# A change to a kernel

A Trainium2 kernel in Tile. Each change is traced through the code before it is run; then its result is given, and at the end why.

## The inputs

From the reference program:

~~~python
kernel_name = 'mk_seq_preln_d2_jaxref_r4_0e266a'
~~~

The reference program's inputs, by name, type and shape:

~~~text
L0_attn_x: float32 [1, 4096, 256]
L0_attn_Wk: float32 [64, 256]
L0_attn_Wv: float32 [64, 256]
L0_attn_Wq: float32 [64, 256]
L0_attn_fast_alpha: float32 []
L0_attn_slow_alpha: float32 []
L0_attn_nm_w1: float32 [128, 64]
L0_attn_nm_b1: float32 [128]
L0_attn_nm_w2: float32 [64, 128]
L0_attn_nm_b2: float32 [64]
L0_attn_ir_w1: float32 [64, 256]
L0_attn_ir_b1: float32 [64]
L0_attn_ir_w2: float32 [1, 64]
L0_attn_ir_b2: float32 [1]
L0_attn_pw: float32 [3, 256]
L0_attn_Wo: float32 [256, 64]
L0_attn_norm_w: float32 [64]
L0_ffn_w_router: float32 [256, 8]
L0_ffn_w1: float32 [8, 256, 1024]
L0_ffn_b1: float32 [8, 1024]
L0_ffn_w2: float32 [8, 1024, 256]
L0_ffn_b2: float32 [8, 256]
L1_attn_time_decay: float32 [256]
L1_attn_time_first: float32 [256]
L1_attn_W_tm: float32 [256, 768]
L1_attn_g1: float32 [256]
L1_attn_b1: float32 [256]
L1_attn_tmk: float32 [1, 1, 256]
L1_attn_tmv: float32 [1, 1, 256]
L1_attn_tmr: float32 [1, 1, 256]
L1_attn_W_cm: float32 [256, 1024]
L1_attn_W_cp: float32 [1024, 256]
L1_attn_g2: float32 [256]
L1_attn_b2: float32 [256]
L1_attn_cmk: float32 [1, 1, 256]
L1_attn_cmr: float32 [1, 1, 256]
L1_ffn_w1_w: float32 [1024, 256]
L1_ffn_w1_s: float32 [1024]
L1_ffn_w2_w: float32 [1024, 256]
L1_ffn_w2_s: float32 [1024]
L1_ffn_h1_w: float32 [1024, 1024]
L1_ffn_h1_s: float32 [1024]
L1_ffn_h2_w: float32 [1024, 1024]
L1_ffn_h2_s: float32 [1024]
L1_ffn_w3_w: float32 [256, 1024]
L1_ffn_w3_s: float32 [256]
~~~

## The kernel

This version passes the check below. Parts that the changes do not touch are left out, as marked.

~~~python
from contextlib import ExitStack
import concourse.bass as bass
import concourse.tile as tile
from concourse import mybir
from concourse.masks import make_identity
from concourse._compat import with_exitstack
F32 = mybir.dt.float32
I32 = mybir.dt.int32
F32R = mybir.dt.float32r
AF = mybir.ActivationFunctionType
ALU = mybir.AluOpType
AX = mybir.AxisListType
P = 128
S = 4096
D = 256
# ... lines 16 to 30 left out
for _name, _w in [
    ("alpha", 2), ("ir_b1", 1), ("ir_b2", 1), ("nm_b1", 1), ("nm_b2", 1), ("norm_w", 1),
    ("b1e", NE * FF // P), ("wd", 2), ("wu", 2), ("g1", 2), ("b1", 2), ("g2", 2), ("b2", 2),
    ("tm", 6), ("cmk", 2), ("cmr", 2), ("s1", 8), ("s2", 8), ("sh1", 8), ("sh2", 8), ("s3", D),
# ... lines 35 to 39 left out
def mk_seq_kernel(ctx: ExitStack, tc: tile.TileContext, a: dict, out: bass.AP):
# ... lines 41 to 69 left out
        o, _ = _COLS[name]
        return vec[:rows, o + i : o + i + 1]
    def cols(name):
        o, w = _COLS[name]
        return vec[:, o : o + w]
# ... lines 75 to 84 left out
    for o, nm in ((0, "WkT"), (DS, "WqT"), (2 * DS, "WvT"), (3 * DS, "pwT")):
# ... lines 86 to 90 left out
    for o, nm in ((0, "WvT"), (DS, "ir_w1T")):
# ... lines 92 to 95 left out
    o, _ = _COLS["ir_b1"]
# ... lines 97 to 112 left out
    def bcast(ap, shape):
        return ap.to_broadcast(shape)
    class Plan:
        def __init__(self, steps=()):
            self.steps = list(steps)
        def at(self, time, rank, step):
            self.steps.append((time, rank, len(self.steps), step))
        def run(self):
            for _, _, _, step in sorted(self.steps, key=lambda s: s[:3]):
                step()
    MIX, OUT, FEED, REST = range(4)
# ... lines 124 to 150 left out
    NF = FF // P
    a1 = ctx_a.enter_context(tc.tile_pool(name="a1", bufs=1))
    a2 = ctx_a.enter_context(tc.tile_pool(name="a2", bufs=2))
    al = cols("alpha")
# ... lines 155 to 164 left out
    with tc.tile_pool(name="pow", bufs=1) as tmp:
# ... lines 166 to 170 left out
        first = tmp.tile([P, P + 1], F32, name="first")
        nc.gpsimd.memset(first, 0.0)
        nc.gpsimd.memset(first[:, 0:1], 1.0)
        for f in range(2):
# ... lines 175 to 187 left out
            nc.vector.tensor_tensor_scan(pw, ab, first, 0.0, ALU.mult, ALU.add)
# ... lines 189 to 195 left out
    before = ac.tile([P, NE, NE], F32, name="before")
# ... lines 197 to 221 left out
    for r in range(2 * NE * S // (8 * P)):
        d, r = (xe_d, ys_d)[r * 8 * P // (NE * S)], r % (NE * S // (8 * P))
        nc.sync.dma_start(
            out=d[r * 8 * P : (r + 1) * 8 * P, :].rearrange("(p r) d -> p r d", r=8),
            in_=bcast(zero.unsqueeze(1), [P, 8, D]),
# ... lines 227 to 258 left out
        base=0, channel_multiplier=-1,
# ... lines 260 to 270 left out
    memory = {"ns": None, "n": 0}
    def moments(b, z, key, i):
# ... lines 273 to 277 left out
    def root(out, x, scale, eps):
        nc.vector.tensor_scalar(out, x, scale, eps, ALU.mult, ALU.add)
# ... lines 280 to 292 left out
    def project(b):
        z = zs[b]
        y = {}
        def mom(i):
            moments(b, y, "ln0", i)
        def roots():
            y["rs"] = a2.tile([P, NT], F32, tag="ln0_rs", name=f"ln0_rs_{b}")
            root(y["rs"], y["mv"][:, :, 1], 1.0, LN_EPS)
        def norm(i):
# ... lines 302 to 304 left out
        def flip(c):
            flipped(y, c, f"xnT_{b}")
        def keep(c):
# ... lines 308 to 359 left out
        def gates():
# ... lines 361 to 364 left out
            nc.vector.tensor_tensor(kd, us, bcast(ndec.unsqueeze(1), [P, NT, 2]), ALU.mult)
# ... lines 366 to 375 left out
        def keys():
            kq = z["KQ"] = KQ[b % 2]
            nc.vector.tensor_tensor(
                kq[:, :, 0, :], y["kq"][:, :, 0, :], bcast(y["rn"][:, :, 0:1], [P, NT, DS]),
                ALU.mult,
            )
        def queries():
            nc.vector.tensor_tensor(
                z["KQ"][:, :, 2:, :], bcast(y["kq"][:, :, 1:2, :], [P, NT, 2, DS]),
                bcast(y["rn"][:, :, 1:2].unsqueeze(3), [P, NT, 2, DS]), ALU.mult,
            )
        def ends():
            z["ke"] = a2.tile([P, NT, 2, DS], F32, tag="ke", name=f"ke_{b}", bufs=3)
            nc.vector.tensor_tensor(
                z["ke"], bcast(z["KQ"][:, :, 0:1, :], [P, NT, 2, DS]),
                bcast(kend.unsqueeze(1).unsqueeze(3), [P, NT, 2, DS]), ALU.mult,
            )
        def starts():
            ly = z["LY"] = a2.tile([P, NT, 2, 2, P], F32, tag="LY0", name=f"LY0_{b}")
            nc.vector.tensor_tensor(
                ly[:, :, :, 1, :DS], bcast(z["KQ"][:, :, 0:1, :], [P, NT, 2, DS]),
                bcast(y["kd"].unsqueeze(3), [P, NT, 2, DS]), ALU.mult,
            )
        def values():
            nc.vector.tensor_tensor(
                z["LY"][:, :, :, 1, DS:], bcast(z["v"].unsqueeze(2), [P, NT, 2, DS]),
                bcast(z["us"].unsqueeze(3), [P, NT, 2, DS]), ALU.mult,
            )
        def logits():
# ... lines 405 to 408 left out
            nc.vector.tensor_tensor(z["pr"], lg, bcast(mx.unsqueeze(2), [P, NT, 3]), ALU.subtract)
        def exps():
            nc.scalar.activation(z["pr"], z["pr"], AF.Exp)
        def shares():
# ... lines 413 to 416 left out
            nc.vector.tensor_tensor(pr, pr, bcast(sm.unsqueeze(2), [P, NT, 3]), ALU.mult)
            z["cr"] = a2.tile([P, NT, 2], F32, tag="cr", name=f"cr_{b}", bufs=4)
            nc.vector.tensor_tensor(
                z["cr"], pr[:, :, 0:2], bcast(al.unsqueeze(1), [P, NT, 2]), ALU.mult
            )
        def overlaps():
# ... lines 423 to 427 left out
            nc.vector.tensor_tensor(
                cw, z["pr"][:, :, 0:2], bcast(oma.unsqueeze(1), [P, NT, 2]), ALU.mult
            )
            nc.vector.tensor_tensor(cw, cw, bcast(qd.unsqueeze(2), [P, NT, 2]), ALU.mult)
        for t, rank, fn in (
            *((-42 + i / 2, REST, lambda i=i: mom(i)) for i in range(NT)), (-40.5, REST, roots),
            *((-38 + i / 2, REST, lambda i=i: norm(i)) for i in range(NT)),
            (-34, MIX, lambda: flip(0)), (-33.5, REST, lambda: keep(0)),
            (-33, MIX, lambda: flip(1)), (-32.5, REST, lambda: keep(1)),
            (-31, MIX, lambda: tokens_(0)), (-30.5, REST, lambda: keep_tokens(0)),
            (-30, MIX, lambda: tokens_(1)), (-29.5, REST, lambda: keep_tokens(1)),
            (-29, MIX, features), (-29, REST, squares), (-28.5, REST, keep_values),
            (-28, REST, gelus), (-27.25, REST, keep_gate),
            (-27.5, REST, norms), (-27, REST, logits), (-25, REST, keys), (-24, REST, queries),
            (-26, MIX, target1), (-25.5, REST, keep_target1), (-25, MIX, importance),
            (-24.5, REST, gates), (-24, MIX, target2), (-23.5, REST, keep_target2),
# ... lines 444 to 446 left out
        ):
            plan.at(4 * PACE * b + t, rank, fn)
    def factors(b, i):
# ... lines 450 to 452 left out
        def flip():
# ... lines 454 to 459 left out
        def keep():
# ... lines 461 to 471 left out
        def lower():
# ... lines 473 to 478 left out
            nc.vector.tensor_tensor(y["G"], bcast(y["pg"][:, 1:2, :], [P, 2, P]), cmask, ALU.mult)
# ... lines 480 to 559 left out
        for t, rank, fn in (
            (-13, MIX, flip), (-12.75, OUT, keep), (-12.5, OUT, decayed), (-9, MIX, gram),
            (-8.75, OUT, lower), (-6, MIX, lambda: turn(0)), (-5.75, OUT, lambda: keep_turn(0)),
            (26, MIX, flip_d), (26.25, OUT, keep_d), (31, MIX, write), (31.25, OUT, keep_write),
            (33, MIX, carry), (33.25, OUT, keep_carry), (34, MIX, read),
        ):
            plan.at(PACE * (NT * b + i) + t, rank, fn)
        for j in range(7):
            t = PACE * (NT * b + i) + 4 * j
            for f in range(2):
                plan.at(t + f / 2, FEED, lambda j=j, f=f: factor(j, f))
            plan.at(t + 1, OUT, lambda j=j: keep_factor(j))
            if j < 5:
                plan.at(t + 2.5, MIX, lambda j=j: turn(j + 1))
                plan.at(t + 2.75, OUT, lambda j=j: keep_turn(j + 1))
    def finish(b):
# ... lines 576 to 583 left out
        def scaled():
            y["o2"] = a1.tile([P, NT, 2, DS], F32, tag="o2", name=f"o2_{b}")
            nc.vector.tensor_tensor(
                y["o2"], z["pP"], bcast(z["cr"].unsqueeze(3), [P, NT, 2, DS]), ALU.mult
# ... lines 588 to 594 left out
        def spread():
            y["ub"] = a1.tile([P, NT, DS], F32, tag="ub", name=f"ub_{b}")
            nc.scalar.copy(y["ub"], bcast(y["er"].unsqueeze(2), [P, NT, DS]))
# ... lines 598 to 601 left out
        def updates():
            y["d0"] = a1.tile([DS, TB], F32, tag="d0", name=f"d0_{b}")
            nc.scalar.activation(y["d0"], y["pu"], AF.Identity, scale=-0.1, bias=one[:DS])
            y["d1"] = a1.tile([DS, TB], F32, tag="d1", name=f"d1_{b}")
            nc.vector.scalar_tensor_tensor(y["d1"], y["pu"], 0.1, z["nuT"], ALU.mult, ALU.mult)
        def neural():
            ns = z["ns"] = a2.tile([DS, TB], F32, tag="ns", name=f"ns_{b}")
            last = memory["ns"]
            nc.vector.tensor_tensor_scan(
                ns, y["d0"], y["d1"], 0.0 if last is None else last[:, TB - 1 : TB],
# ... lines 612 to 614 left out
        def reads():
            w2 = a1.tile([P, NT, 2, DS], F32, tag="w2", name=f"w2_{b}")
            nc.vector.tensor_tensor(
                w2, z["W"], bcast(z["cw"].unsqueeze(3), [P, NT, 2, DS]), ALU.mult
# ... lines 619 to 630 left out
        def add_neural():
            on = y["on"] = a1.tile([P, NT, DS], F32, tag="on", name=f"on_{b}")
            nc.vector.tensor_tensor(
                on, y["pn"], bcast(z["pr"][:, :, 2:3], [P, NT, DS]), ALU.mult
# ... lines 635 to 642 left out
        def norm_o():
            nc.vector.tensor_tensor(
                y["o"], y["o"], bcast(y["rm"].unsqueeze(2), [P, NT, DS]), ALU.mult
            )
        def flip_o():
            y["po"] = psb([DS, TB], f"po_{b}")
            for i in range(NT):
                nc.tensor.transpose(y["po"][:, i * P : (i + 1) * P], y["o"][:, i, :], ident)
        def keep_o():
            y["oT"] = a1.tile([DS, TB], F32, tag="oT", name=f"oT_{b}")
            nc.scalar.activation(
                y["oT"], y["po"], AF.Identity, scale=col("norm_w", rows=DS)
# ... lines 655 to 666 left out
        for t, rank, fn in (
            (56, REST, errors), (56.5, REST, offsets), (57, REST, squares), (57.5, REST, scaled),
            (59.5, REST, surprise), (61.5, REST, spread), (60.5, REST, reads), (61.5, REST, reads2),
            (63, MIX, flip_u), (63.5, REST, updates),
            (65, REST, neural), (68, MIX, flip_n), (68.5, REST, add_neural), (70, REST, squares_o),
            (71, REST, roots_o), (73, REST, norm_o), (75, MIX, flip_o), (75.5, REST, keep_o),
            (77, MIX, lambda: out_(0)), (77.5, REST, lambda: add_out(0)),
            (78, MIX, lambda: out_(1)), (78.5, REST, lambda: add_out(1)),
        ):
            plan.at(4 * PACE * b + t, rank, fn)
    def route(b):
# ... lines 678 to 680 left out
        def mom(i):
            moments(b, y, "ln1", i)
# ... lines 683 to 686 left out
        def roots():
            y["rs"] = a2.tile([P, NT], F32, tag="ln1_rs", name=f"ln1_rs_{b}")
            root(y["rs"], y["mv"][:, :, 1], 1.0, LN_EPS)
        def norm(i):
# ... lines 691 to 693 left out
        def flip(c):
            flipped(y, c, f"xr_{b}")
        def keep(c):
# ... lines 697 to 707 left out
        def below():
# ... lines 709 to 711 left out
            nc.vector.tensor_tensor(
                y["pr"], y["pl"], bcast(mx.unsqueeze(2), [P, NT, NE]), ALU.subtract
# ... lines 714 to 716 left out
        def probs():
# ... lines 718 to 721 left out
            nc.vector.tensor_tensor(pr, pr, bcast(sm.unsqueeze(2), [P, NT, NE]), ALU.mult)
            y["pj"], y["pi"] = bcast(pr.unsqueeze(2), sh), bcast(pr.unsqueeze(3), sh)
        def equal():
            y["eq"] = a1.tile(sh, F32, tag="eq", name=f"eq_{b}")
            nc.vector.tensor_tensor(y["eq"], y["pj"], y["pi"], ALU.is_equal)
            nc.vector.tensor_tensor(y["eq"], y["eq"], bcast(before.unsqueeze(1), sh), ALU.mult)
# ... lines 728 to 745 left out
        def places():
# ... lines 747 to 752 left out
            nc.vector.tensor_tensor(
                sp, sel[:, :, bs, :], bcast(pos.unsqueeze(1), [P, 2, NT, NE]), ALU.mult
# ... lines 755 to 773 left out
            after = a2.tile([P, 2 * NT], F32, tag="after", name=f"after_{b}")
# ... lines 775 to 782 left out
        def entries():
            sn = [P, NSLOT, 2 * NT]
            y["en"] = a1.tile(sn, F32, tag="en", name=f"en_{b}")
            nc.vector.tensor_tensor(
                y["en"], bcast(y["nr"].unsqueeze(1), sn), bcast(sid.unsqueeze(2), sn), ALU.is_equal
            )
            nc.vector.tensor_tensor(
                y["en"], y["en"],
                bcast(y["sf"].rearrange("p q i -> p (q i)").unsqueeze(1), sn), ALU.mult,
# ... lines 792 to 806 left out
        def gates():
            sg = a2.tile([P, 2, NT, NE], F32, tag="sp", name=f"sg_{b}")
            nc.vector.tensor_tensor(
                sg, sel[:, :, bs, :], bcast(y["pr"].unsqueeze(1), [P, 2, NT, NE]), ALU.mult
            )
            nc.vector.tensor_reduce(gate[:, :, bs], sg, AX.X, ALU.add)
        for t, rank, fn in (
            *((i / 2, REST, lambda i=i: mom(i)) for i in range(NT)), (1.5, REST, roots),
            *((3.5 + i / 2, REST, lambda i=i: norm(i)) for i in range(NT)),
            (6, MIX, lambda: flip(0)), (6.5, REST, lambda: keep(0)),
            (7, MIX, lambda: flip(1)), (7.5, REST, lambda: keep(1)),
            (9, MIX, logits), (9.5, REST, below), (12, REST, exps), (14, REST, probs),
            (15, REST, equal), (16, REST, ranks), (17, REST, chosen), (19, MIX, counts),
            (19.5, REST, places), (20.5, REST, lambda: sends(0)), (21.5, REST, lambda: sends(1)),
            (20.5, REST, firsts), (22, MIX, count_firsts), (22.5, REST, numbers), (23.5, REST, entries),
            (24.5, REST, table), (25, REST, gates),
        ):
            plan.at(4 * PACE * b + (ROUTE if b < NB - 1 else LAST) + t, rank, fn)
    def full_slots():
        y = {}
        def pick():
            sh, n = [P, NFULL, NE * NFULL], NE * NFULL
            full = a1.tile([P, NE, NFULL], F32, tag="full", name="full")
            nc.vector.tensor_tensor(full, bcast(run.unsqueeze(2), [P, NE, NFULL]), offs, ALU.subtract)
            nc.vector.tensor_scalar(full, full, float(SL), None, ALU.is_ge)
            full = full.rearrange("p e j -> p (e j)")
            rank = a1.tile([P, n], F32, tag="frank", name="frank")
            nc.vector.tensor_tensor_scan(rank, ones[:, :n], full, 0.0, ALU.mult, ALU.add)
            nc.vector.tensor_tensor(rank, rank, full, ALU.mult)
            at = a1.tile(sh, F32, tag="fat", name="fat")
            nc.vector.tensor_tensor(
                at, bcast(rank.unsqueeze(1), sh), bcast(sid[:, 1 : NFULL + 1].unsqueeze(2), sh),
                ALU.is_equal,
            )
            nc.vector.tensor_tensor(
                at, at, bcast(offs.rearrange("p e j -> p (e j)").unsqueeze(1), sh), ALU.mult
# ... lines 843 to 847 left out
            nc.vector.tensor_tensor(
                ge, bcast(y["off"][0:1].unsqueeze(2), [1, NFULL, NE]),
                bcast(ebase[0:1].unsqueeze(1), [1, NFULL, NE]), ALU.is_ge,
# ... lines 851 to 878 left out
        for t, rank, fn in (
            (25.2, REST, pick), (25.3, MIX, turn), (26, REST, marks), (26.5, MIX, before_),
            (27, REST, without),
        ):
            plan.at(4 * PACE * FULL + ROUTE + t, rank, fn)
    def gelu(out, x, bias):
        nc.scalar.activation(out, x, AF.Gelu_apprx_tanh, bias=bias)
    def full_slot(k, ups, downs):
        z = {}
        def tokens():
            z["e"] = nc.values_load(expk[0:1, k : k + 1], engines=[on.SP], min_val=0, max_val=NE - 1)
            z["row"] = nc.values_load(
                offk[0:1, k : k + 1], engines=[on.SP], min_val=0, max_val=NE * S - SL
            )
            if k < 2:
                if k == 0:
                    early["xg"] = a1.tile([P, NT, D], F32, tag="xn", name="xg_f")
                z["xg"] = early["xg"][:, NS2 * k : NS2 * (k + 1), :]
            else:
                z["xg"] = a1.tile([P, NS2, D], F32, tag=("vh", "hn")[k - 2], name=f"xg_f{k}")
            nc.sync.dma_start(
                out=z["xg"], in_=xe_d[bass.ds(z["row"], SL), :].rearrange("(i p) d -> p i d", p=P)
            )
        def fetch():
            z["w1"] = a2.tile([P, 2, FF], F32, tag="LY0", name=f"w1_f{k}")
            nc.sync.dma_start(
                out=z["w1"], in_=a["w1"][bass.ds(z["e"], 1)].rearrange("e (c p) h -> p (e c) h", p=P)
            )
            z["b1"] = me.tile([P, NF], F32, tag="b1", name=f"b1_f{k}", bufs=2)
            nc.sync.dma_start(out=z["b1"], in_=a["vecs"][:, bass.ds(z["e"] * NF + OB1, NF)])
            z["b2"] = me.tile([P, D], F32, tag="b2", name=f"b2_f{k}", bufs=2)
            nc.sync.dma_start(
                out=z["b2"], in_=a["b2"][bass.ds(z["e"], 1), :].to_broadcast([P, D])
            )
# ... lines 913 to 918 left out
        def flip():
# ... lines 920 to 925 left out
        def keep():
# ... lines 927 to 951 left out
        def store():
# ... lines 953 to 955 left out
        plan.at(FULL_AT, REST, tokens)
        if k == 0:
            plan.at(FULL_AT + 0.1, REST, fetch)
            plan.at(FULL_AT + 0.2, REST, fetch2)
        plan.at(ups[0] - 2, MIX, flip)
        plan.at(ups[0] - 1.5, OUT, keep)
        du, dd = (ups[1] - ups[0]) / NF, (downs[1] - downs[0]) / NF
        for h in range(NF):
            plan.at(ups[0] + du * h, FEED, lambda h=h: up(h))
            plan.at(ups[0] + du * (h + 1), OUT, lambda h=h: keep_up(h))
        for i in range(NS2):
            for q in range(NF // 2):
                plan.at(downs[0] + dd * (4 * i + q), FEED, lambda i=i, q=q: down(i, q))
            plan.at(downs[0] + dd * (4 * i + 4), OUT, lambda i=i: add(i))
        plan.at(downs[1] + 0.1, REST, store)
        return fetch, fetch2
    def table_end():
# ... lines 973 to 976 left out
        po = psb([1, NREST], "po_t")
        nc.tensor.matmul(po, ones[:, 0:1], slots[:, :NREST], start=True, stop=True)
        off = a1.tile([1, NREST], F32, tag="toff", name="off")
        nc.vector.tensor_copy(off, po)
# ... lines 981 to 983 left out
        nc.vector.tensor_tensor(
            ge, bcast(off.unsqueeze(2), sn), bcast(ebase[0:1].unsqueeze(1), sn), ALU.is_ge
# ... lines 986 to 993 left out
    NREST = NSLOT - NFULL
# ... lines 995 to 997 left out
    at = (
        ((END - 25, END - 17), (END - 17, END - 5)), ((END - 5, END + 3), (END + 3, END + 12.5)),
        ((END + 13, END + 21), (END + 21, END + 29)), ((END + 29, END + 37), (END + 37, END + 45)),
    )
# ... lines 1002 to 1020 left out
    FFW = (
        ("w1r", "w1T", 2, FF), ("w2r", "w2T", 2, FF), ("h1r", "h1T", NF, FF), ("h2r", "h2T", NF, FF),
        ("w3r", "w3T", NF, D),
    )
    CH = 1024
    flag = moe_c.tile([P, 1], F32, name="flag")
    flagi = moe_c.tile([1, 1], I32, name="flagi")
    FFP = [(nm, src, j, CH // n, n) for nm, src, k, n in FFW for j in range(0, k, CH // n)]
    odd = mt.tile([P, len(FFP)], F32, name="odd", bufs=1)
    def ff_check(plan, time, q):
        nm, src, j, kc, n = FFP[q]
        z = {}
        def load():
            z["t"] = mt.tile([P, kc, n], F32, tag="fft", name=f"fft_{q}", bufs=1)
            nc.sync.dma_start(
                out=z["t"], in_=a[src][j * P : (j + kc) * P, :].rearrange("(c p) n -> p c n", p=P)
            )
        def differences():
            r = mt.tile([P, kc, n], F32R, tag="ffr", name=f"ffr_{q}", bufs=1)
            nc.vector.tensor_copy(r, z["t"])
            nc.vector.tensor_tensor(z["t"], z["t"], r.bitcast(F32), ALU.not_equal)
            nc.vector.tensor_reduce(
                odd[:, q : q + 1], z["t"].rearrange("p c n -> p (c n)"), AX.X, ALU.max
            )
        for k, step in ((0, load), (9.5, differences)):
            plan.at(time + k, REST, step)
    def ff_flag():
        nc.vector.tensor_reduce(flag, odd, AX.X, ALU.max)
        pfl = psc([1, P], "pfl")
        nc.tensor.transpose(pfl, flag, ident)
        nc.vector.tensor_reduce(flag[0:1, :], pfl, AX.X, ALU.max)
        nc.vector.tensor_copy(flagi, flag[0:1, :])
    w_tm = rw.tile([P, 2, 3 * D], F32, name="w_tm")
# ... lines 1054 to 1060 stand in the diff
        turn, t = t // TURN, t % TURN
        for (t0, at0), (t1, at1) in zip(AMONG, AMONG[1:]):
            if t0 <= t < t1:
                return 13 * SLOT + 3 * SLOT * turn + at0 + (at1 - at0) * (t - t0) / (t1 - t0)
    def experts(slots, last):
        plan = Plan()
        s0 = slots[0]
        def slot(s):
            z = {}
            def fetch():
                e = nc.values_load(expi[0:1, s : s + 1], engines=[on.SP], min_val=0, max_val=NE - 1)
                z["row"] = nc.values_load(
                    offi[0:1, s : s + 1], engines=[on.Pool], min_val=0, max_val=NE * S - SL
                )
                z["xg"] = mt.tile([P, NS2, D], F32, tag="xg", name=f"xg_{s}", bufs=3)
                nc.gpsimd.dma_start(
                    out=z["xg"],
                    in_=xe_d[bass.ds(z["row"], SL), :].rearrange("(i p) d -> p i d", p=P),
                )
                z["w1"] = mw.tile([P, 2, FF], F32, tag="w1", name=f"w1_{s}")
                nc.sync.dma_start(
                    out=z["w1"], in_=a["w1"][bass.ds(e, 1)].rearrange("e (c p) h -> p (e c) h", p=P)
                )
                z["b1"] = mw.tile([P, NF], F32, tag="b1", name=f"b1_{s}", bufs=3)
                nc.sync.dma_start(out=z["b1"], in_=a["vecs"][:, bass.ds(e * NF + OB1, NF)])
                z["e"] = e
                z["b2"] = mw.tile([P, D], F32, tag="b2", name=f"b2_{s}", bufs=3)
                nc.sync.dma_start(out=z["b2"], in_=a["b2"][bass.ds(e, 1), :].to_broadcast([P, D]))
            def fetch2():
                z["w2"] = mw.tile([P, NF, D], F32, tag="w2", name=f"w2_{s}")
                nc.sync.dma_start(
                    out=z["w2"],
                    in_=a["w2"][bass.ds(z["e"], 1)].rearrange("e (c p) n -> p (e c) n", p=P),
                )
            def flip():
# ... lines 1096 to 1102 left out
            def keep():
# ... lines 1104 to 1128 left out
            def store():
# ... lines 1130 to 1133 left out
            plan.at(base - SLOT - NF + 0.5 if s > s0 + 1 else s - s0 - 20, REST, fetch)
            plan.at(base - 0.1 if s > s0 + 1 else s - s0 - 20, REST, fetch2)
            plan.at(base - NF + 0.5, MIX, flip)
            plan.at(base - NF + 1, OUT, keep)
            for h in range(NF):
                plan.at(base + h, FEED, lambda h=h: up(h))
                plan.at(base + h + 1, OUT, lambda h=h: keep_up(h))
            base += SLOT + (NF if s < last else 0)
            for i in range(NS2):
                for k in range(NF // 2):
                    plan.at(base + 4 * i + k, FEED, lambda i=i, k=k: down(i, k))
                plan.at(base + 4 * i + 4, OUT, lambda i=i: add(i))
            plan.at(base + NF, REST, store)
# ... lines 1147 to 1151 left out
        for k, (w, nm) in enumerate(((w_tm, "W_tm"), (w_cm, "W_cm"), (w_cp, "W_cp"))):
# ... lines 1153 to 1155 left out
                    out=w, in_=a[nm].rearrange("(c p) n -> p c n", p=P)
                ),
            )
        for q in range(len(FFP)):
            ff_check(plan, 12 * q, q)
        plan.at(12 * len(FFP) + 4, REST, ff_flag)
        return plan
    def other_slots(s):
        if s < NREST:
            with tc.If(n_slots > s):
                with tc.manual_schedule():
                    experts([s], s).run()
                other_slots(s + 1)
    TC = 256
    NC = S // TC
    NI = TC // P
    mhalf = moe_c.tile([P, 2, NI], F32, name="mhalf")
    nc.gpsimd.memset(mhalf, -0.5)
    def root_of(rs, var):
        nc.vector.tensor_scalar(rs, var, LN_EPS, None, ALU.add)
        nc.gpsimd.tensor_tensor(rs, rs, mhalf[:, 0, :], ALU.pow)
    def half_tanh(x):
        nc.scalar.activation(x, x, AF.Tanh, scale=0.5)
    def tokens(d, n):
        return d[n * TC : (n + 1) * TC, :].rearrange("(i p) d -> p i d", p=P)
    TURN = 22
    WHEN = dict(
        load=2, gathers=(-2, -1, 0, 1), combine=12, moments=13, roots=13, norm_a=14, norm_i=14,
        flip_a=16, keep_a=16, flip_i=17, keep_i=17, project=(19, 26, 34), share=(18, 25, 33),
        mix=(20, 27, 35),
        maxima=26, steps=27, decays=28, sums=29, logs=30, differences=31, sides=32, weights=34,
        gates=37, values=36, state=37, total=38, invert=(41, 42, 43, 43), divide=44, gated=45,
# ... lines 1188 to 1194 stand in the diff
        c1 = own.enter_context(tc.tile_pool(name="c1", bufs=1))
        c2 = own.enter_context(tc.tile_pool(name="c2", bufs=2))
        at = plan.at
        omt = cc.tile([P, 6], F32, name="omt")
        nc.vector.tensor_scalar(omt, cols("tm"), -1.0, 1.0, ALU.mult, ALU.add)
        omk = cc.tile([P, 2], F32, name="omk")
        nc.vector.tensor_scalar(omk, cols("cmk"), -1.0, 1.0, ALU.mult, ALU.add)
        omr = cc.tile([P, 2], F32, name="omr")
        nc.vector.tensor_scalar(omr, cols("cmr"), -1.0, 1.0, ALU.mult, ALU.add)
        carry = {}
        for nm, start in (("m", NEG_INF), ("s", 0.0), ("bb", NEG_INF), ("aa", 0.0)):
            carry[nm] = cc.tile([P, 2, 1], F32, name=f"carry_{nm}")
            nc.gpsimd.memset(carry[nm], start)
        zs = [{} for _ in range(NC)]
        def stats(srcs, nm, part):
            n = len(srcs)
            sb = c2.tile([P, n, 6], F32, tag=f"st_{part}", name=f"{nm}_st")
            mv = c2.tile([P, n, 2], F32, tag=f"mv_{part}", name=f"{nm}_mv")
            for i, x in enumerate(srcs):
                nc.vector.bn_stats(out=sb[:, i, :], in_=x)
                nc.vector.bn_aggr(out=mv[:, i, :], in_=sb[:, i, :])
            return mv
        def normed(srcs, mv, rs, nm):
            y = c2.tile([P, NI, D], F32, tag="tok", name=nm)
            for i, x in enumerate(srcs):
                nc.vector.tensor_scalar(
                    y[:, i, :], x, mv[:, i, 0:1], rs[:, i : i + 1], ALU.subtract, ALU.mult
                )
            return y
        def flipped(src, nm):
            pt = psb([P, 2, TC], nm)
            for c in range(2):
                for i in range(NI):
# ... lines 1228 to 1231 left out
        def fetch(n):
            z = zs[n]
            def load():
                if n == 0:
                    z["x"] = cc.tile([P, NI, D], F32, name="xt_0")
                else:
                    z["x"] = c2.tile([P, NI, D], F32, tag="x", name=f"xt_{n}", bufs=5)
                nc.sync.dma_start(out=z["x"], in_=tokens(x1_d, n))
            def gather(q, i):
                if q == 0 and i == 0:
                    z["yg"] = c1.tile([P, 2, NI, D], F32, tag="yg", name=f"yg_{n}")
                t = n * NI + i
                nc.gpsimd.indirect_dma_start(
                    out=z["yg"][:, q, i, :], out_offset=None, in_=ys_d,
                    in_offset=bass.IndirectOffsetOnAxis(ap=placei[:, q, t : t + 1], axis=0),
                )
            base = TURN * n
            at(base + WHEN["load"], REST, load)
            for q in range(2):
                for i in range(NI):
                    at(base + WHEN["gathers"][2 * q + i], REST, lambda q=q, i=i: gather(q, i))
        def time_mix(n):
            z = zs[n]
            base = TURN * n
            def combine():
                x = z["xs"] = [z["x"][:, i, :] for i in range(NI)]
                for q in range(2):
                    for i in range(NI):
                        t = n * NI + i
# ... lines 1261 to 1264 left out
            def moments():
                z["mv"] = stats(z["xs"], f"ln2_{n}", "t")
            def roots():
                rs = z["rs"] = c2.tile([P, 2, NI], F32, tag="rs_t", name=f"rs_t_{n}")
# ... lines 1269 to 1288 left out
            def keep_i():
                xiT = z["xiT"] = c2.tile([P, 2, TC], F32, tag="fT", name=f"xiT_{n}")
                for c in range(2):
                    nc.scalar.activation(
                        xiT[:, c, :], z["pi"][:, c, :], AF.Identity, scale=col("g1", c),
                        bias=col("b1", c),
                    )
            def share(j):
                z["xm", j] = c2.tile([P, 2, TC], F32, tag="xm", name=f"xm_{n}_{j}", bufs=1)
                for h in range(2):
                    nc.scalar.activation(
                        z["xm", j][:, h, :], z["xaT"][:, h, :TC], AF.Identity,
                        scale=omt[:, 2 * j + h : 2 * j + h + 1],
# ... lines 1302 to 1318 left out
            for rank, step in (
                (REST, combine), (REST, moments), (REST, roots), (REST, norm_a), (MIX, flip_a),
                (REST, keep_a), (REST, norm_i), (MIX, flip_i), (REST, keep_i),
            ):
                at(base + WHEN[step.__name__], rank, step)
            for j in range(3):
                at(base + WHEN["project"][j], MIX, lambda j=j: project(j))
                at(base + WHEN["share"][j], REST, lambda j=j: share(j))
                at(base + WHEN["mix"][j], REST, lambda j=j: mix(j))
        def wkv(n):
# ... lines 1329 to 1337 left out
            def keep(nm, y):
                nc.vector.tensor_copy(carry[nm], y[:, :, -1:])
            def maxima():
                m = with_last("wm", "m")
                for h in range(2):
                    nc.vector.tensor_tensor_scan(
                        m[:, h, 1:], bcast(col("wd", h), [P, TC]), z["kvr", 0][:, h, :],
                        carry["m"][:, h, :], ALU.add, ALU.max,
                    )
                keep("m", m)
# ... lines 1348 to 1360 left out
            def sums():
# ... lines 1362 to 1367 left out
                keep("s", s_)
            def logs():
                nc.scalar.activation(z["eb"], z["s"], AF.Ln, bias=eps8)
            def differences():
                bb = with_last("wa", "bb")
                nc.vector.tensor_tensor(bb[:, :, 1:], z["m"][:, :, 1:], z["eb"], ALU.add)
                keep("bb", bb)
# ... lines 1375 to 1389 left out
            def weights():
                nc.scalar.activation(z["e1"], z["e1"], AF.Exp)
                nc.scalar.activation(z["d"], z["d"], AF.Exp, scale=-1.0)
# ... lines 1393 to 1402 left out
            def state():
# ... lines 1404 to 1409 left out
                keep("aa", aa)
# ... lines 1411 to 1431 left out
            for rank, step in (
                (REST, maxima), (REST, steps), (REST, decays), (REST, sums), (MIX, logs),
                (REST, differences), (REST, sides), (REST, weights), (REST, gates), (REST, values),
                (REST, state), (REST, total), (REST, divide), (REST, gated), (REST, result),
            ):
                at(base + WHEN[step.__name__], rank, step)
            for q in range(4):
                at(base + WHEN["invert"][q], REST, lambda q=q: invert(q))
        def channel_mix(n, turn):
            z = zs[n]
            base = TURN * turn
            def flip_back():
                if n == 0:
                    nc.scalar.copy(z["x2T"][:, :, 0:1], zs[NC - 1]["x2T"][:, :, TC : TC + 1])
                z["px"] = psc([P, NI, D], f"px2_{n}")
                for i in range(NI):
# ... lines 1448 to 1452 left out
            def moments():
                z["mv"] = stats([z["px"][:, i, :] for i in range(NI)], f"ln4_{n}", "c")
            def roots():
                z["rs"] = c2.tile([P, NI], F32, tag="rs_c", name=f"rs_c_{n}")
                root_of(z["rs"], z["mv"][:, :, 1])
            def norm():
                z["xn"] = normed(
                    [z["px"][:, i, :] for i in range(NI)], z["mv"], z["rs"], f"xc_{n}"
                )
            def flip():
                z["pc"] = flipped(z["xn"], f"xcT_{n}")
            def keep():
                xnT = z["xnT"] = c2.tile([P, 2, TC], F32, tag="fT", name=f"xcT_{n}")
                for c in range(2):
                    nc.scalar.activation(
                        xnT[:, c, :], z["pc"][:, c, :], AF.Identity, scale=col("g2", c),
                        bias=col("b2", c),
                    )
            def shares():
                z["xk"] = c1.tile([P, 2, TC], F32, tag="xk", name=f"xk_{n}")
                z["rr"] = c1.tile([P, 2, TC], F32, tag="rr", name=f"rr_{n}")
                for t, w in ((z["rr"], omr), (z["xk"], omk)):
                    for c in range(2):
                        nc.scalar.activation(
                            t[:, c, :], z["x2T"][:, c, :TC], AF.Identity, scale=w[:, c : c + 1]
# ... lines 1478 to 1488 left out
            def mix(g, h):
                nc.vector.scalar_tensor_tensor(
                    z["k2"][:, g, h], z["pk", g, h], col("cmk", h),
                    bcast(z["xk"][:, h : h + 1, :], [P, 2, TC]), ALU.mult, ALU.add,
# ... lines 1493 to 1522 left out
            def flip_out():
                z["py"] = psb([P, NI, D], f"py_{n}")
                for i in range(NI):
# ... lines 1526 to 1532 left out
            for rank, name, step in (
                (MIX, "flip_back", flip_back), (REST, "moments_c", moments), (REST, "roots_c", roots),
                (REST, "norm_c", norm), (MIX, "flip_c", flip), (REST, "keep_c", keep),
                (REST, "shares", shares), (REST, "share_r", share_r), (OUT, "gate_r", gate_r),
                (REST, "gated_c", gated), (REST, "total_c", total), (MIX, "flip_out", flip_out),
                (REST, "result_c", result),
            ):
                at(base + WHEN[name], rank, step)
            for (g, h), t in zip(((0, 0), (0, 1), (1, 0), (1, 1)), WHEN["up"]):
                at(base + t, MIX, lambda g=g, h=h: up(g, h))
                for q, step in ((1, mix), (2, relu), (2, square)):
                    at(base + t + q, REST, lambda step=step, g=g, h=h: step(g, h))
            for (c, half), t in zip(((0, 0), (0, 1), (1, 0), (1, 1)), WHEN["down"]):
                at(base + t, MIX, lambda c=c, half=half: down(c, half))
        chunks = []
        for n in range(NC):
            fetch(n)
# ... lines 1550 to 1552 left out
            chunks.append((n, lambda z=zs[n]: z["x"], TURN * (n or NC) + WHEN["done"]))
        return chunks
    def ff_split(own, plan):
        d2 = own.enter_context(tc.tile_pool(name="d2", bufs=2))
        at = plan.at
        TP = 2 * TC
        banks = [0]
        def psf(shape, name):
            banks[0] += 1
            if banks[0] % 4:
                return psa(shape, name)
            return ps.tile(shape, F32, tag="p", name=name, bufs=1)
        def halves(tag, shape, nm, bufs=None):
            return [
                d2.tile(shape, F32R, tag=f"{tag}{u}", name=f"{nm}_{u}", bufs=bufs) for u in ("hi", "lo")
# ... lines 1568 to 1573 left out
        def pair(p, two, base):
            z = {"part": {}}
            def moments(g):
                n, x, _ = two[g]
                st = d2.tile([P, NI, 6], F32, tag="st", name=f"ln5_st_{n}", bufs=1)
                mv = z["mv"] = d2.tile([P, NI, 2], F32, tag="mv", name=f"ln5_mv_{n}", bufs=1)
                for i in range(NI):
                    nc.vector.bn_stats(out=st[:, i, :], in_=x()[:, i, :])
                    nc.vector.bn_aggr(out=mv[:, i, :], in_=st[:, i, :])
            def roots(g):
                z["rs"] = d2.tile([P, NI], F32, tag="rs", name=f"ln5_rs_{two[g][0]}", bufs=1)
                root_of(z["rs"], z["mv"][:, :, 1])
            def norm(g):
                n, x, _ = two[g]
                z["xn"] = d2.tile([P, NI, D], F32, tag="xn", name=f"xf_{n}", bufs=1)
                for i in range(NI):
# ... lines 1590 to 1593 left out
            def flip(g):
                z["pt"] = psf([P, 2, TC], f"xfT_{two[g][0]}")
                for c in range(2):
                    for i in range(NI):
# ... lines 1598 to 1601 left out
            def keep(g):
                if g == 0:
                    z["x"] = halves("x", [P, 2, TP], f"xf_p{p}", 1)
                hi, lo = (x[:, :, g * TC : (g + 1) * TC] for x in z["x"])
                nc.scalar.copy(hi, z["pt"])
                nc.vector.tensor_tensor(lo, z["pt"], hi.bitcast(F32), ALU.subtract)
            def fetch(q):
                w = d2.tile([P, FF], F32R, tag="part", name=f"part_{p}_{q}", bufs=4)
                if q < 4:
                    v = w.rearrange("p (i c n) -> p i c n", i=2, c=2)
                    cut = slice(2 * q * P, 2 * (q + 1) * P)
                    srcs = [(v[:, i], a[nm][:, cut]) for i, nm in enumerate(("w1T", "w2T"))]
                else:
                    if q < 4 + 2 * NF:
                        nm, j = ("h1T", "h2T")[(q - 4) // NF], (q - 4) % NF
                        src = a[nm][:, j * P : (j + 1) * P]
                    else:
                        j = q - 4 - 2 * NF
                        src = a["w3T"][j * FF // 2 : (j + 1) * FF // 2, :]
                    v = w.rearrange("p (c n) -> p c n", n=src.shape[1])
                    srcs = [(v, src)]
                z["part"][q] = v
                for o, src in srcs:
                    nc.gpsimd.dma_start(out=o, in_=src.rearrange("(c p) n -> p c n", p=P))
            def first(j):
                for i in range(2):
                    z["h0", j, i] = psf([P, TP], f"pf{i}_{p}_{j}")
                    for c in range(2):
                        product(
                            z["h0", j, i], z["part"][j // 2][:, i, c, (j % 2) * P : (j % 2 + 1) * P],
                            z["x"], c, 2,
                        )
            def layer(l, src, j, half):
                nm = ("sh1", "sh2")[l]
                if half == 0:
# ... lines 1637 to 1656 stand in the diff
                    nc.vector.scalar_tensor_tensor(
                        h, z["h0", j, 1], col("s2", j), sl, ALU.mult, ALU.mult
# ... lines 1659 to 1664 stand in the diff
            def again(g):
# ... lines 1666 to 1692 stand in the diff
                            t + 2 * j + half, FEED,
# ... lines 1694 to 1703 stand in the diff
        d2 = own.enter_context(tc.tile_pool(name="d2", bufs=2))
        def part(nm, k, j, n, q):
            t = d2.tile([P, k, n], F32, tag="w", name=f"{nm}_{q}_{j}", bufs=3)
            nc.sync.dma_start(
                out=t, in_=a[nm][:, j * n : (j + 1) * n].rearrange("(c p) n -> p c n", p=P)
            )
            return t
        w3s = load_rows(d1, "w3s", a["w3T"])
        for b in range(NB):
            xb = d1.tile([P, NT, D], F32, tag="x", name=f"xb_{b}")
            nc.sync.dma_start(
                out=xb, in_=x2_d[b * TB : (b + 1) * TB, :].rearrange("(i p) d -> p i d", p=P)
            )
            xn = d1.tile([P, NT, D], F32, tag="xn", name=f"xg_{b}")
            layernorm(d2, [xb[:, i, :] for i in range(NT)], xn, f"ln6_{b}")
            xnT = d1.tile([P, 2, TB], F32, tag="xnT", name=f"xgT_{b}")
            to_features(xn, NT, lambda c, pt: nc.vector.tensor_copy(xnT[:, c, :], pt), f"xgT_{b}")
            cur = d2.tile([P, NF, TB], F32, tag="h", name=f"g0_{b}")
            for j in range(NF):
                p1 = psa([P, TB], f"pg1_{b}_{j}")
                p2 = psb([P, TB], f"pg2_{b}_{j}")
                for pp, nm in ((p1, "w1T"), (p2, "w2T")):
                    w = part(nm, 2, j, P, b)
                    for c in range(2):
                        nc.tensor.matmul(pp, w[:, c, :], xnT[:, c, :], start=(c == 0), stop=(c == 1))
                sl = d2.tile([P, TB], F32, tag="sl", name=f"gl_{b}_{j}")
                nc.scalar.activation(sl, p1, AF.Silu, scale=col("s1", j))
                nc.vector.scalar_tensor_tensor(cur[:, j, :], p2, col("s2", j), sl, ALU.mult, ALU.mult)
            for nm, src in (("sh1", "h1T"), ("sh2", "h2T")):
                nxt = d2.tile([P, NF, TB], F32, tag="h", name=f"g{nm}_{b}")
                for j in range(NF):
                    w = part(src, NF, j, P, b)
# ... lines 1736 to 1740 left out
                    nc.scalar.activation(nxt[:, j, :], pp, AF.Gelu, scale=col(nm, j))
                cur = nxt
            ot = d1.tile([P, NT, D], F32, tag="ot", name=f"og_{b}")
            for i in range(NT):
# ... lines 1745 to 1750 left out
                nc.vector.tensor_tensor(ot[:, i, :], pp, cols("s3"), ALU.mult)
                nc.gpsimd.tensor_tensor(ot[:, i, :], ot[:, i, :], xb[:, i, :], ALU.add)
            nc.sync.dma_start(
                out=out[b * TB : (b + 1) * TB, :].rearrange("(i p) d -> p i d", p=P), in_=ot
# ... lines 1755 to 1758 left out
    later = [s for s in front.steps if s[0] >= CUT]
    both = first_slots()
    for t, rank, _, step in front.steps[: len(front.steps) - len(later)]:
        both.at(among(t), rank, step)
# ... lines 1763 to 1767 left out
    with ExitStack() as own:
# ... lines 1769 to 1771 left out
        for n, x, time in chunks:
            plan.at(time, REST, lambda n=n, x=x: nc.sync.dma_start(out=tokens(x2_d, n), in_=x()))
        for p in range(NC // 2):
            two = chunks[2 * p : 2 * p + 2]
            pair(p, two, two[1][2])
# ... lines 1777 to 1783 left out
def kernel(**inputs):
# ... lines 1785 to 1797 left out
    parts = {
# ... lines 1799 to 1816 left out
        "sh1": chunks(g[M1 + "h1_s"]),
        "sh2": chunks(g[M1 + "h2_s"]),
        "s3": spread(g[M1 + "w3_s"]),
# ... lines 1820 to 1859 left out
~~~

## The check

Each version is built for the chip and then run in the instruction-level simulator with its race detector on. The run must end, and the outputs must be finite and agree with the reference within bounds. A version can fail by a data race, a semaphore race, a deadlock, NaN or inf, wrong values, a read of memory that it has not written, or a refusal by the build. The simulator fills memory that was never written with NaN and refuses most reads of bytes that still belong to an earlier tile. Tile gives a tile its slot at its first write; tiles of one tag take their slots in the order in which the code first writes them, while other ready work may be reordered; a deadlock over slots is found when the kernel is built.

## Change 1, to the kernel above

~~~diff
--- before.py
+++ after.py
@@ -1054,7 +1054,7 @@
     w_cm = rw.tile([P, 2, FF], F32, name="w_cm")
     w_cp = rw.tile([P, NF, D], F32, name="w_cp")
     SLOT = 2 * NF
-    CUT = 126
+    CUT = 120
     NSURE = 2 * S // SL + 3 - NFULL
     AMONG = ((0, 0.0), (6, 8.3), (7, 9.5), (8, 12.5), (12, 24.5), (22, 3.0 * SLOT))
     def among(t):
@@ -1188,7 +1188,7 @@
         result=46,
         flip_back=48, moments_c=50, roots_c=50, norm_c=51.5, shares=53, flip_c=54, keep_c=54,
         up=(57, 58, 60, 61), share_r=60, gate_r=61, down=(66, 67, 68, 69), gated_c=69, total_c=71,
-        flip_out=73, result_c=74, done=81,
+        flip_out=73, result_c=74, done=75,
     )
     def mixing(own, plan):
         cc = own.enter_context(tc.tile_pool(name="cc", bufs=1))
@@ -1637,20 +1637,24 @@
                     z[nm, j] = psf([P, TP], f"p{nm}_{p}_{j}")
                 for k in range(half * NF // 2, (half + 1) * NF // 2):
                     product(z[nm, j], z["part"][4 + NF * l + j][:, k, :], z[src], k, NF)
-            def last(i):
-                if i % 2 == 0:
-                    z["po"] = psf([P, NI, D], f"pf3_{p}_{i}")
-                for k in range(NF):
+            def last(i, ks):
+                if ks[0] == 0:
+                    if i < 3:
+                        bank = psf([P, D] if i < 2 else [P, NI, D], f"pf3_{p}_{i}")
+                        z["po", i] = bank if i < 2 else bank[:, 0, :]
+                    if i == 2:
+                        z["po", 3], z["two"] = bank[:, 1, :], bank
+                for k in ks:
                     for u in range(2):
                         nc.tensor.matmul(
-                            z["po"][:, i % 2, :], z["sh2"][u][:, k, i * P : (i + 1) * P],
+                            z["po", i], z["sh2"][u][:, k, i * P : (i + 1) * P],
                             z["part"][4 + 2 * NF + k // 4][:, k % 4, :],
                             start=(k == 0 and u == 0), stop=(k == NF - 1 and u == 1),
                         )
             def act(nm, j):
                 if j == 0:
                     z[nm] = halves("h", [P, NF, TP], f"{nm}_{p}")
-                h = d2.tile([P, TP], F32, tag="hf", name=f"hf_{nm}_{p}_{j}")
+                h = z[nm, "h", j] = d2.tile([P, TP], F32, tag="hf", name=f"hf_{nm}_{p}_{j}", bufs=3)
                 if nm == "h0":
                     sl = d2.tile([P, TP], F32, tag="sl", name=f"sl_{p}_{j}")
                     nc.scalar.activation(sl, z["h0", j, 0], AF.Silu, scale=col("s1", j))
@@ -1659,6 +1663,8 @@
                     )
                 else:
                     nc.scalar.activation(h, z[nm, j], AF.Gelu, scale=col(nm, j))
+            def split(nm, j):
+                h = z[nm, "h", j]
                 hi, lo = z[nm]
                 nc.scalar.copy(hi[:, j, :], h)
                 nc.vector.tensor_tensor(lo[:, j, :], h, hi[:, j, :].bitcast(F32), ALU.subtract)
@@ -1666,27 +1672,32 @@
                 n = two[g][0]
                 z["xo", g] = d2.tile([P, NI, D], F32, tag="xo", name=f"xo_{n}")
                 nc.sync.dma_start(out=z["xo", g], in_=tokens(x2_d, n))
-            def scale(g):
-                z["ot"] = d2.tile([P, NI, D], F32, tag="ot", name=f"ot_{two[g][0]}")
-                nc.vector.tensor_tensor(
-                    z["ot"], z["po"], bcast(cols("s3").unsqueeze(1), [P, NI, D]), ALU.mult
-                )
+            def scale(i):
+                if i % NI == 0:
+                    z["ot", i // NI] = d2.tile([P, NI, D], F32, tag="ot", name=f"ot_{two[i // NI][0]}")
+                if i < 2:
+                    nc.vector.tensor_tensor(z["ot", 0][:, i, :], z["po", i], cols("s3"), ALU.mult)
+                else:
+                    nc.vector.tensor_tensor(
+                        z["ot", 1], z["two"], bcast(cols("s3").unsqueeze(1), [P, NI, D]), ALU.mult
+                    )
             def store(g):
-                nc.vector.tensor_tensor(z["ot"], z["ot"], z["xo", g], ALU.add)
-                nc.sync.dma_start(out=tokens(out, two[g][0]), in_=z["ot"])
+                nc.vector.tensor_tensor(z["ot", g], z["ot", g], z["xo", g], ALU.add)
+                nc.sync.dma_start(out=tokens(out, two[g][0]), in_=z["ot", g])
             for g in range(2):
                 for t, rank, step in (
-                    (1, REST, moments), (1, REST, roots), (2, REST, norm), (5, MIX, flip),
-                    (5, REST, keep),
+                    (1, REST, moments), (1, REST, roots), (2, REST, norm), (4.5, MIX, flip),
+                    (4.5, REST, keep),
                 ):
                     at(two[g][2] + t, rank, lambda step=step, g=g: step(g))
-                for t, rank, step in ((45, REST, again), (49, OUT, scale), (50, REST, store)):
+                for t, rank, step in ((44, REST, again), (49, REST, store)):
                     at(base + t + 2 * g, rank, lambda step=step, g=g: step(g))
             for j in range(NF):
-                at(base + 7 + j, FEED, lambda j=j: first(j))
-                at(base + 8 + j, OUT, lambda j=j: act("h0", j))
+                at(base + 6 + j, FEED, lambda j=j: first(j))
+                at(base + 7 + j, OUT, lambda j=j: act("h0", j))
+                at(base + 7 + j + (1.2 if j < NF - 1 else 0.1), OUT, lambda j=j: split("h0", j))
             for l, src in ((0, "h0"), (1, "sh1")):
-                t = base + 15 + 2 * NF * l
+                t = base + 14 + 2 * NF * l
                 for j in range(NF):
                     for half in range(2):
                         at(
@@ -1694,10 +1705,17 @@
                             lambda l=l, src=src, j=j, half=half: layer(l, src, j, half),
                         )
                     at(t + 2 * j + 2, OUT, lambda l=l, j=j: act(("sh1", "sh2")[l], j))
-            for i in range(2 * NI):
-                at(base + 47 + i, FEED, lambda i=i: last(i))
+                    at(t + 2 * j + (2.1 if j < NF - 1 else 2), OUT, lambda l=l, j=j: split(("sh1", "sh2")[l], j))
+            at(base + 46, FEED, lambda: last(0, range(NF - 2)))
+            at(base + 46.5, FEED, lambda: last(1, range(NF - 2)))
+            at(base + 47, FEED, lambda: last(0, range(NF - 2, NF)))
+            at(base + 47, FEED, lambda: last(1, range(NF - 2, NF)))
+            for i in range(2, 2 * NI):
+                at(base + 46 + i, FEED, lambda i=i: last(i, range(NF)))
+            for i in range(3):
+                at(base + (50 if i == 2 else 48), OUT, lambda i=i: scale(i))
             for q in range(4 + 2 * NF + 2):
-                at(base + 2 * q + (2.6 if q == 2 else 1.3), MIX, lambda q=q: fetch(q))
+                at(base + 2 * q + (1.6 if q == 2 else 0.3), MIX, lambda q=q: fetch(q))
         return pair
     def ff_whole(own):
         d1 = own.enter_context(tc.tile_pool(name="d1", bufs=1))
~~~

### Trace

1. Hunks, in order.
- `CUT` 126 to 120: moves the border between steps interleaved with experts and `later`.
- `done` 81 to 75: moves x2 stores and pair bases.
- `last(i, ks)`: three `psf` banks per pair instead of two; keys `z["po", i]`, `z["two"]`.
- `act`: `hf` bufs 2 to 3, tile kept as `z[nm, "h", j]`; new `split` writes hi/lo.
- `scale(i)`, `store(g)`: keys `z["ot", g]`.
- Times: flip/keep 4.5, `again` 44, `store` 49, `first` 6+j, layers from 14, `last` from 46, `fetch` one earlier.

2. `done`. The chunk tuple is `TURN * (n or NC) + WHEN["done"]`, with `result_c=74`. For n=1 the result is at 96, the x2 store at 97, `moments` at 98. For n=15 these are 404, 405, 406; for n=0, in turn 16, 426, 427, 428. Is x read before it is final? `result_c` at +74 precedes +75. Slots of tag "x" (bufs=5): n=6 loads at 134 and takes the slot of n=1, last used by `norm` at 99. Closed by `bufs=5` and these times.

3. `CUT`. `later = [s for s in front.steps if s[0] >= CUT]`, and the rest goes through `among(t)`. t just under 120 gives turn 5, rest below 10, inside the interval (8, 12). The piecewise times are increasing: 12.5 to 24.5 there, and 3*SLOT at 22 joins the next turn. Order is kept. If `front` holds the mixing steps, result_c of chunk 2 sits at 118, below 120, as 118 sat below 126; load 5 is at 112 and load 6 at 134, the same side of both cuts. The slice by length supposes sorted steps; the lines that build `front` and the later plan are left out, so this is not judged further.

4. `first` and its inputs. Pair spacing is 44, with base = `two[1][2]` and two[0] at base-22. flip/keep g=0 fall at base-17.5, g=1 at base+4.5; `norm` is at +2. `first(0)` reads both halves of `z["x"]` at base+6. Flip has MIX rank 0, keep REST rank 3, same time. The next pair's keep g=0 is at base+26.5 while `first(7)` is at base+13: the bufs=1 x halves are free.

5. `act`/`split`. h0: act(j) at 7+j, OUT, ahead of first(j+1), FEED, at the same time. split(j) at 8.2+j for j<7; split(7) at 14.1. Does a layer read a half before it is written? layer(0, j=0, half 0) at 14 reads k 0..3; split(3) was at 11.2. Half 1 at 15 reads k 4..7; split(6) is at 14.2, split(7) at 14.1. Written.
For sh1: act(j) at 16+2j, split(j) at 16.1+2j, and j=7 both at 30, OUT; insertion order puts act first, and `sorted(... s[:3])` keeps that. layer 1 starts at 30 as FEED, after OUT. For sh2, split(6) is at 44.1 and split(7) at 46, OUT.

6. `hf` slots. act(j) at 7+j, act(j+1) at 8+j, split(j) at 8.2+j: two live. act(j+2) at 9+j takes the third, act(j+3) at 10+j needs act(j)'s tile, last read at 8.2+j. The end has split(7) at 14.1 before split(6) at 14.2, and sh1 act(0) only at 16. No slot wait points forward. The key `z["h0", "h", j]` does not meet `z["h0", j, 0]`.

7. "h" halves. Their first write now sits in split. Taking the pool's 2 slots: sh2 takes h0's slot, h0 last read at 29, sh2's first write at 32.1. Next h0 is written at base+52.2 over sh1, last read at 45. Next sh1 is written at base+60.1 over sh2, last read by last(3) at 49. Closed.

8. `last`. At 46: `last(0, range(6))`, reading sh2 k 0..5; split(5) was at 42.1. Weights `4 + 2*NF + k//4` are parts 20 and 21, fetched at 40.3 and 42.3. At 46.5, last(1) the same. At 47, ks = 6, 7 for both; split(7) at 46. `ks[0]` is 6, so no new bank is taken. start only at k=0, u=0; stop at k=7, u=1.
Two groups are open together: does one start clear the other's bits? The Trainium skill (PSUM page) says a first matmul clears has_written over its whole 2 KiB bank in the quadrants written. i=0 and i=1 each call `psf([P, D])`, and PSUM tiles are padded to a bank, so they lie apart. i=2 and 3 share `bank`, but last(2) runs all eight k at 48 before last(3) starts at 49; only bits are cleared, so group 2's data stays. `bank` is bound for i=2 where `z["po", 3]` is set; i=3 skips both branches.

9. PSUM rotation. `psf` gives every fourth call tag "p", bufs=1; the others go to `psa`. Live tiles: two per `first(j)` until act(j); one layer tile plus a brief flip at 26.5; last(0), last(1) from 46 to `scale` at 48 (OUT, ahead of last(2), FEED). The next pair's flip at base+48.5 sits beside last(2): two live. scale(2) at 50 is OUT, ahead of the next first(0) at 50, FEED. Could a "p" tile await a reader later in code? Three calls lie between uses of "p", and never more than two of these tiles are live. Three calls instead of two only turn the phase. Definitions of `psa` and of the mixing users are left out; their sharing cannot be settled on the page.

10. `part`, bufs=4. q=4 at 8.3 needs q=0, used at 6 and 7. q=7 at 14.3 needs q=3, used at 12 and 13. q=12 at 24.3 needs q=8, used at 22 and 23. q=21 at 42.3 needs q=17, used at 40 and 41. Next pair: q=0 at base+44.3 needs 18 (43); q=1 at 46.3 needs 19 (45); q=2 at base+49.6 needs 20, last read by last(3) at 49; q=3 at 50.3 needs 21. The 1.6 exception for q=2 is what closes that one. Reads follow fetches: part 2 at 5.6, first(4) at 10.

11. `scale`/`store`. i=0 creates `z["ot", 0]`; i=1 writes its second half; i=2 creates `z["ot", 1]` and reads `z["two"]`, both groups closed at 49. Shapes [P, 256] against `cols("s3")` of width 256, one PSUM input, VectorE: legal. store(0) at 49 follows 48; store(1) at 51 follows 50. `again` at 44 and 46 reads x2 stored at base-22 and base. Two ot and two xo tiles per pair: the next pair is 44 later.

12. Space. Growth is one `hf` buffer, 512*4 = 2048 bytes a partition. The pool total cannot be formed from the printed lines.

13. Weighing. No printed line yields a missing write, a forward slot wait or a cleared open group. The riskiest new access is the interleaved last(0)/last(1) accumulation, closed by `psf([P, D] if i < 2 ...)` giving each its own bank. What remains is unseen space and unseen PSUM sharing. The forecast is a pass.

Verdict before the run: it passes the check (chance of passing: 82 in 100).

### Result

The version passed the check. It also gave the right result on a Trainium2 chip.

## Why change 1 passed

A near version read memory that it had not written, or went out of bounds:

~~~text
RuntimeError: Attempt to read data for sbuf tensor sh2_0_hi_11302 (id: 1738) accessed memory that's potentially conflicting with
  - h0_0_hi_10685 (line 1567, id: 1655)
~~~

From that version to this one (the hunks that bear on the fault; 2 others are left out):

~~~diff
--- before.py
+++ after.py
@@ -1638,11 +1638,15 @@
                 for k in range(half * NF // 2, (half + 1) * NF // 2):
                     product(z[nm, j], z["part"][4 + NF * l + j][:, k, :], z[src], k, NF)
-            def last(i):
-                if i % 2 == 0:
-                    z["po"] = psf([P, NI, D], f"pf3_{p}_{i}")
-                for k in range(NF):
+            def last(i, ks):
+                if ks[0] == 0:
+                    if i < 3:
+                        bank = psf([P, D] if i < 2 else [P, NI, D], f"pf3_{p}_{i}")
+                        z["po", i] = bank if i < 2 else bank[:, 0, :]
+                    if i == 2:
+                        z["po", 3], z["two"] = bank[:, 1, :], bank
+                for k in ks:
                     for u in range(2):
                         nc.tensor.matmul(
-                            z["po"][:, i % 2, :], z["sh2"][u][:, k, i * P : (i + 1) * P],
+                            z["po", i], z["sh2"][u][:, k, i * P : (i + 1) * P],
                             z["part"][4 + 2 * NF + k // 4][:, k % 4, :],
                             start=(k == 0 and u == 0), stop=(k == NF - 1 and u == 1),
@@ -1698,7 +1706,13 @@
                         )
                     at(t + 2 * j + 2, OUT, lambda l=l, j=j: act(("sh1", "sh2")[l], j))
-                    at(t + 2 * j + 2.1, OUT, lambda l=l, j=j: split(("sh1", "sh2")[l], j))
-            for i in range(2 * NI):
-                at(base + 46 + i, FEED, lambda i=i: last(i))
+                    at(t + 2 * j + (2.1 if j < NF - 1 else 2), OUT, lambda l=l, j=j: split(("sh1", "sh2")[l], j))
+            at(base + 46, FEED, lambda: last(0, range(NF - 2)))
+            at(base + 46.5, FEED, lambda: last(1, range(NF - 2)))
+            at(base + 47, FEED, lambda: last(0, range(NF - 2, NF)))
+            at(base + 47, FEED, lambda: last(1, range(NF - 2, NF)))
+            for i in range(2, 2 * NI):
+                at(base + 46 + i, FEED, lambda i=i: last(i, range(NF)))
+            for i in range(3):
+                at(base + (50 if i == 2 else 48), OUT, lambda i=i: scale(i))
             for q in range(4 + 2 * NF + 2):
                 at(base + 2 * q + (1.6 if q == 2 else 0.3), MIX, lambda q=q: fetch(q))
~~~

The place where this could most easily break is the last k slices of sh2 against the early start of `last`. In the near version `split` for sh2, j=7, ran at base+30+14+2.1 = base+46.1, while `last(0)` ran at base+46 over `range(NF)`. Its matmuls at k=7 were therefore written before `split` had filled `hi[:, 7, :]` and `lo[:, 7, :]`. That "h" slot had belonged to h0, so the simulator refused the read: `sh2_0_hi_11302` conflicts with `h0_0_hi_10685`. The message names the pair of tiles, and the slice k=7 follows from the times.

Here two lines keep order. `at(base + 46, FEED, lambda: last(0, range(NF - 2)))` stops at k=5, and k=6, 7 come at base+47. The term `(2.1 if j < NF - 1 else 2)` puts split(7) at base+46 as OUT, which `MIX, OUT, FEED, REST = range(4)` sorts ahead of FEED.

The interleaving leaves groups 0 and 1 open together. Each has its own `psf([P, D])` tile, and so its own bank. That matters by the Trainium skill's zero-region rule on its PSUM page. Groups 2 and 3 share a bank one after the other.

The deciding rule, each slice written in program order before its read, comes from the check and the message.

The trace in hindsight. Steps 5 and 8 decided it: split(7) at 46, OUT; k 0..5 read at 46; k 6, 7 at 47. Step 13 ranks the bank separation as the riskiest access, while the near run failed on the split order, which step 8 had closed.

Step 3 rested on the left-out building of `front`, step 9 on `psa` and the mixing users, step 12 on an unformed total. Step 4's "two[0] at base-22" assumes a chunk order. The pass settles space, slot deadlock and PSUM sharing for the simulator; the chip result was right as well.

To carry over. When a consumer in a time-sorted plan is moved earlier or cut into k ranges, compare the time and rank of the last slice's write with the first read of that slice, and give accumulation groups left open together separate banks.
